# A change to a kernel

A Trainium2 kernel in raw Bass. Each change is traced through the code before it is run; then its result is given, and at the end why.

## The inputs

From the reference program:

~~~python
kernel_name = 'mk_prb_d1_jaxref_r8_0ba156'
~~~

The reference program's inputs, by name, type and shape:

~~~text
L0_attn_X: float32 [2, 1024, 256]
L0_attn_W_in: float32 [256, 768]
L0_attn_b_in: float32 [768]
L0_attn_W_out: float32 [256, 256]
L0_attn_b_out: float32 [256]
L0_attn_gamma: float32 [256]
L0_attn_beta: float32 [256]
L0_ffn_gate_w: float32 [16, 256]
L0_ffn_w_gate: float32 [16, 256, 176]
L0_ffn_w_up: float32 [16, 256, 176]
L0_ffn_w_down: float32 [16, 176, 256]
L0_ffn_sw_gate: float32 [256, 352]
L0_ffn_sw_up: float32 [256, 352]
L0_ffn_sw_down: float32 [352, 256]
~~~

## The kernel

This version passes the check below. Parts that the changes do not touch are left out, as marked.

~~~python
from contextlib import ExitStack
import concourse.bass as bass
from concourse import mybir
P = 128
TOKENS, D, BATCH = 2048, 256, 2
TILES = TOKENS // P
G = 4
GROUPS = TILES // G
TILES_B = TILES // BATCH
DC = D // P
ROT = D // 2
HALF = ROT // 2
E, TOP, CAP = 16, 4, 128
I = 176
# ... lines 15 to 17 left out
VR = D + E
VRK = VR + D
IS = 352
SC = [P, P, IS - 2 * P]
# ... lines 22 to 39 stand in the diff
MIX_BANK = (7, 1, 6, 7, 1, 6, 7, 1, 0, 2, 3, 6, 7, 1, 0, 2)
F32 = mybir.dt.float32
F32R = mybir.dt.float32r
F16 = mybir.dt.float16
BF16 = mybir.dt.bfloat16
I32 = mybir.dt.int32
U32 = mybir.dt.uint32
ALU = mybir.AluOpType
ACT = mybir.ActivationFunctionType
AX = mybir.AxisListType
# ... lines 50 to 53 left out
C_ASEL = C_EXP + E
C_TOK = C_ASEL + SLOT_A
C_SPARE = C_TOK + TILES
C_ALL = C_SPARE + 1
H_TRI = 0
H_ONE = H_TRI + P
# ... lines 60 to 67 stand in the diff
    with ctx:
        def sb(name, shape, dt=F32):
            return ctx.enter_context(nc.sbuf_tensor(name, shape, dt))
        def sem(name):
            return ctx.enter_context(nc.semaphore(name))
        def sems(name, n):
            return [sem(f"{name}{i}") for i in range(n)]
        rows = nc.dram_tensor("rows", (TOKENS + CAP, ROW), F32, kind="Internal").ap()
        ysum = nc.dram_tensor("ysum", (TOKENS + CAP, D), F32, kind="Internal").ap()
        cst, hst = sb("cst", [P, C_ALL]), sb("hst", [P, H_ALL], F16)
        ident = cst[:, C_ID:C_ID + P]
# ... lines 79 to 85 stand in the diff
        one_col, expo = sb("one_col", [P, 1]), sb("expo", [P, G, 2])
        glast, one_row, minus_row = sb("glast", [1, P]), sb("one_row", [1, P]), sb("minus_row", [1, P])
        minus_bet = sb("minus_bet", [P, DC, P])
        wkvr_s = sb("wkvr_s", [P, DC, 2, VRK], F32R)
        sw_s = sb("sw_s", [P, DC, 2, 2 * IS], F32R)
        swd_s = sb("swd_s", [P, 3, 2, D], F32R)
        wqt, wo, aw = sb("wqt", [P, DC, D]), sb("wo", [P, DC, D]), sb("aw", [P, BATCH, DC, D])
        bqc = sb("bqc", [P, DC])
# ... lines 94 to 100 left out
        vr_all = sb("vr_all", [P, TILES, VR])
        st6, mv, rr, vv, nm = sb("st6", [P, G, 6]), sb("mv", [P, TILES, 2]), sb("rr", [P, TILES]), sb("vv", [P, TILES]), sb("nm", [P, TILES])
        pw, s2 = sb("pw", [P, TILES, 2]), sb("s2", [P, TILES])
        nrm, wprod, wtok = sb("nrm", [P, TILES, 2]), sb("wprod", [P, TILES]), sb("wtok", [P, TILES])
        junk = sb("junk", [P, 4, D], BF16)
# ... lines 106 to 113 stand in the diff
        ra, rb = sb("ra", [P, G, E], F16), sb("rb", [P, G, E], F16)
        diag, tb = sb("diag", [P, SLOT_B, E]), sb("tb", [P, SLOT_B])
        spread = sb("spread", [P, SLOT_A, SLOT_B], F16)
        one_junk = sb("one_junk", [P, 1])
        slot_e, idx = sb("slot_e", [P, E]), sb("idx", [P, E], I32)
        xg, eo = sb("xg", [P, G, ROW]), sb("eo", [P, G, D])
# ... lines 120 to 125 left out
        wf = home_b[:, 0:DC * VRK].rearrange("p (c n) -> p c n", c=DC)
        hot = home_b[:, :].bitcast(F16).rearrange("p (k n) -> p k n", k=2)
        n_a, n_b = G * SLOT_A * E, G * SLOT_B * E
        oa = hot[:, :, 0:n_a].rearrange("p k (t n) -> p k t n", t=G)
        oat = hot[:, :, n_a:2 * n_a].rearrange("p k (t n) -> p k t n", t=G)
        ob = hot[:, :, 2 * n_a:2 * n_a + n_b].rearrange("p k (t n) -> p k t n", t=G)
        ph = home_b[:, :].rearrange("p (j n) -> p j n", j=4)
        w_flat = wgu[:, :, :, :].rearrange("p j c n -> p (j c n)")
# ... lines 134 to 140 stand in the diff
        def f(ap):
            return ap.bitcast(F32)
        x_in = sems("x_in", len(LOADS))
        id_in, cst_in, gb_in, vr_in, kq_in, sw_in, gr_in, mix_in, trg_in = (
            sem(n) for n in ("id_in", "cst_in", "gb_in", "vr_in", "kq_in", "sw_in", "gr_in", "mix_in", "trg_in"))
        zero_set, ones_set, table_set, pads_saved, ysum_set, xn_saved, wd_saved = (
            sem(n) for n in ("zero_set", "ones_set", "table_set", "pads_saved", "ysum_set", "xn_saved", "wd_saved"))
        ew_in, gath = sems("ew_in", G), sems("gath", G)
        bn_done, ag_done, ve_done, rr_done, vv_done, v2_done, v2_pool, pow_done, first_done, norm_done = (
            sem(n) for n in ("bn_done", "ag_done", "ve_done", "rr_done", "vv_done", "v2_done", "v2_pool", "pow_done", "first_done", "norm_done"))
        gl_done, sv_done, wf_done, whi_done, wlo_done, klo_done, bq_done, bqc_done, wq_done = (
            sem(n) for n in ("gl_done", "sv_done", "wf_done", "whi_done", "wlo_done", "klo_done", "bq_done", "bqc_done", "wq_done"))
# ... lines 153 to 162 stand in the diff
            sem(n) for n in ("xt_e", "xgt_done", "gu_done", "silu_done", "mid_done", "d_done", "eo_done", "scat_done"))
        sh_done, sg_done, sm_done, hi_m, lo_m, dn_done, kept = (
            sem(n) for n in ("sh_done", "sg_done", "sm_done", "hi_m", "lo_m", "dn_done", "kept"))
        vsq_done, ksq_done, wp_done, w_done, prod_done, tab_done, acc_done = (
            sem(n) for n in ("vsq_done", "ksq_done", "wp_done", "w_done", "prod_done", "tab_done", "acc_done"))
        red_done, cs_done, comb_done, acol_done, aw_done, m_done, m_hi, m_lo = (
            sem(n) for n in ("red_done", "cs_done", "comb_done", "acol_done", "aw_done", "m_done", "m_hi", "m_lo"))
        s2_done, att_done, half_done, ot_pool, ot_dve = (
            sem(n) for n in ("s2_done", "att_done", "half_done", "ot_pool", "ot_dve"))
        y_in, out_sent = sems("y_in", GROUPS), sems("out_sent", 2 * GROUPS)
# ... lines 173 to 180 left out
        def load_of(t):
            return next(k for k, (a, b) in enumerate(LOADS) if a <= t < b)
# ... lines 183 to 190 left out
        def _(sp):
            def load_x(k):
                a, b = LOADS[k]
                sp.dma_start(x_all[:, a:b, :], x_v[:, a:b, :]).then_inc(x_in[k], 16)
# ... lines 195 to 204 left out
            load_x(0)
            sp.dma_start(wi[:, :, 0:VR], w_v[:, :, 0:VR]).then_inc(vr_in, 16)
# ... lines 207 to 215 stand in the diff
            sp.dma_start(swd[:, 0:2, :], sw_d[0:2 * P, :].rearrange("(c p) n -> p c n", p=P)).then_inc(sw_in, 16)
            sp.dma_start(swd[0:SC[2], 2, :], sw_d[2 * P:IS, :]).then_inc(sw_in, 16)
            sp.dma_start(wqt[:, :, :], wq_t.rearrange("(c p) n -> p c n", p=P)).then_inc(gr_in, 16)
            sp.dma_start(gam_b, gam_row.partition_broadcast(P)).then_inc(gr_in, 16)
# ... lines 220 to 256 left out
        def _(pool):
            pool.memset(acc[:, :, :], 0.0).then_inc(zero_set, 1)
            pool.memset(minus_bet[:, :, :], 0.0).then_inc(ones_set, 1)
# ... lines 260 to 271 stand in the diff
                pool.wait_ge(v2_pool, 3 * k - 1)
                nc.gpsimd.tensor_scalar(pw[:, a:b, 0], vv[:, a:b], 1.0, EPS, ALU.mult, ALU.add).then_inc(v2_pool, 1)
                pool.wait_ge(v2_pool, 3 * k)
                nc.gpsimd.tensor_tensor(xn_all[:, a:b, INV:RSTD + 1:RSTD - INV], pw[:, a:b, :], expo[:, 0:b - a, :], ALU.pow).then_inc(pow_done, 1)
                pool.wait_ge(pow_done, k + 2)
                for t in range(a, b):
                    nc.gpsimd.tensor_scalar(sh[:, t, :], x_all[:, t, :], nm[:, t:t + 1], xn_all[:, t, RSTD:RSTD + 1],
                                            ALU.add, ALU.mult).then_inc(norm_done, 1)
# ... lines 280 to 299 stand in the diff
            for c in range(DC):
# ... lines 301 to 313 stand in the diff
                nc.gpsimd.indirect_dma_start(out=xg[:, e % G, :], out_offset=None, in_=rows,
                                             in_offset=bass.IndirectOffsetOnAxis(ap=idx[:, e:e + 1], axis=0)).then_inc(gath[e % G], 16)
            def scatter(e):
                pool.wait_ge(eo_done, e + 1)
                if e:
                    pool.wait_ge(scat_done, 16 * e)
                nc.gpsimd.indirect_dma_start(out=ysum, out_offset=bass.IndirectOffsetOnAxis(ap=idx[:, e:e + 1], axis=0),
                                             in_=eo[:, e % G, :], in_offset=None, compute_op=ALU.add).then_inc(scat_done, 16)
            def weights(k):
                a, b = G * k, G * k + G
                pool.wait_ge(vsq_done, b)
                pool.wait_ge(ksq_done, b)
                nc.gpsimd.tensor_tensor(wprod[:, a:b], nrm[:, a:b, 0], nrm[:, a:b, 1], ALU.mult).then_inc(wp_done, 1)
                pool.wait_ge(wp_done, k + 1)
                nc.gpsimd.tensor_tensor(wtok[:, a:b], wprod[:, a:b], expo[:, :, 1], ALU.pow).then_inc(w_done, 1)
            def rotate(i):
                j = i % 4
                pool.wait_ge(prod_done, 2 * i + 2)
# ... lines 332 to 344 stand in the diff
                if e in WEIGHTS:
                    weights(WEIGHTS[e])
# ... lines 347 to 353 left out
            def add_y(t):
                pool.wait_ge(y_in[t // G], 16)
                nc.gpsimd.tensor_tensor(sh[:, t, :], sh[:, t, :], yin[:, t, :], ALU.add).then_inc(ot_pool, 1)
# ... lines 357 to 365 left out
        @block.scalar
        def _(act):
# ... lines 368 to 374 stand in the diff
                nc.scalar.activation(wkvr_s[:, cs_, 0, n], wf[:, cs_, n], ACT.Copy).then_inc(whi_done, 1)
            def hi_one(t):
                act.wait_ge(t_done, t + 1)
                nc.scalar.activation(xt_all[:, t, 0, :, :], bank[t][:, 0:D].rearrange("p (c n) -> p c n", c=DC), ACT.Copy).then_inc(hi_done, 1)
# ... lines 379 to 382 left out
            def keep_values(t):
                act.wait_ge(vr_done, t + 1)
                nc.scalar.activation(vr_all[:, t, :], bank[2 + t % 2][:, 0:VR], ACT.Copy).then_inc(v_kept, 1)
            def keep_keys(i):
                act.wait_ge(k_done, i + 1)
                nc.scalar.activation(k_all[:, i, :], bank[4 + i % 2][:, 0:D], ACT.Copy).then_inc(k_kept, 1)
            def tokens_of(g):
# ... lines 390 to 396 stand in the diff
                act.wait_ge(exs_done, b // G)
                nc.scalar.activation(ex[:, a:b, :], ex[:, a:b, :], ACT.Exp).then_inc(exp_done, 1)
            def square(t, keys):
                if t >= 2:
                    act.wait_ge(ksq_done if keys else vsq_done, t - 1)
                if keys:
                    nc.scalar.activation(junk[:, t % 2, :], k_all[:, t, :], ACT.Square, accum_out=nrm[:, t, 0:1]).then_inc(ksq_done, 1)
                else:
# ... lines 405 to 421 stand in the diff
                    nc.scalar.activation(swd_s[:, 0:2, 0, :], swd[:, 0:2, :], ACT.Copy).then_inc(sw_hi, 1)
                    nc.scalar.activation(swd_s[0:SC[2], 2, 0, :], swd[0:SC[2], 2, :], ACT.Copy).then_inc(sw_hi, 1)
                if t in (8, 10):
                    c = (t - 8) // 2
                    act.wait_ge(swf_done, c + 1)
# ... lines 427 to 436 stand in the diff
                g, c = q // 3, q % 3
                n, k = SC[c], q % 2
                if q >= 2:
                    act.wait_ge(sm_done, q - 1)
                act.wait_ge(sh_done, q + 1)
                nc.scalar.activation(sg[0:n, k, :], bank[pair][0:n, :], ACT.Silu).then_inc(sg_done, 1)
            def shared_hi(q):
                g, c = q // 3, q % 3
                n, k = SC[c], q % 2
                act.wait_ge(sm_done, q + 1)
# ... lines 447 to 461 left out
            def weigh(e):
# ... lines 463 to 466 left out
                nc.scalar.activation(eo[:, j, :], bank[5][:, 0:D], ACT.Copy, scale=xg[:, j, D + e:D + e + 1]).then_inc(eo_done, 1)
# ... lines 468 to 513 left out
                act.dma_start(out_v[:, t:t + 2, :], sh[:, t:t + 2, :]).then_inc(out_sent[t // 2], 16)
# ... lines 515 to 522 stand in the diff
                    nc.vector.bn_stats(st6[:, t % G, :], x_all[:, t, :]).then_inc(bn_done, 1)
# ... lines 524 to 537 stand in the diff
                nc.vector.tensor_scalar(pw[:, a:b, 0], vv[:, a:b], EPS, None, ALU.add).then_inc(v2_done, 1)
                dve.wait_ge(pow_done, 1)
                for t in range(a, b):
                    nc.vector.tensor_scalar(sh[:, t, :], x_all[:, t, :], mv[:, t, 0:1], xn_all[:, t, RSTD:RSTD + 1],
                                            ALU.subtract, ALU.mult).then_inc(first_done, 1)
            def lo_one(t):
                dve.wait_ge(hi_done, t + 1)
                nc.vector.tensor_tensor(xt_all[:, t, 1, :, :], bank[t][:, 0:D].rearrange("p (c n) -> p c n", c=DC),
                                        f(xt_all[:, t, 0, :, :]), ALU.subtract).then_inc(lo_done, 1)
            def lo_pair(u):
                dve.wait_ge(hi_done, u + 2)
                pair = slice(2 * u, 2 * u + 2)
                nc.vector.tensor_tensor(xt_all[:, pair, 1, :, :].rearrange("p t c n -> p t (c n)"),
                                        bank[(u + 1) % 2][:, :].rearrange("p (t n) -> p t n", t=2),
# ... lines 552 to 574 stand in the diff
                dve.wait_ge(rank_done, g + 1)
                if g:
                    dve.wait_ge(hot_done, 2 * g)
                nc.vector.tensor_scalar(ra[:, :, :], cols, ROUND, -ROUND, ALU.add, ALU.add).then_inc(ra_done, 1)
                dve.wait_ge(ra_done, g + 1)
                nc.vector.tensor_tensor(rb[:, :, :], cols, ra[:, :, :], ALU.subtract).then_inc(rb_done, 1)
                if g == 0:
                    dve.wait_ge(klo_done, 1)
                if g >= 2:
# ... lines 584 to 591 stand in the diff
            def weights(a, b, k):
                n = b - a
                dve.wait_ge(exp_done, k + 1)
                dve.wait_ge(mask_done, b // G)
                nc.vector.tensor_tensor(em[:, 0:n, :], ex[:, a:b, :], mask16[:, a:b, :], ALU.mult).then_inc(wd_chain, 1)
                nc.vector.tensor_reduce(zsum[:, a:b], ex[:, a:b, :], axis=AX.X, op=ALU.add).then_inc(wd_chain, 1)
                dve.wait_ge(wd_chain, 5 * k + 1)
                nc.vector.tensor_reduce(esum[:, a:b], em[:, 0:n, :], axis=AX.X, op=ALU.add).then_inc(wd_chain, 1)
                dve.wait_ge(wd_chain, 5 * k + 3)
                nc.vector.scalar_tensor_tensor(esum[:, a:b], zsum[:, a:b], 1e-20, esum[:, a:b], ALU.mult, ALU.add).then_inc(wd_chain, 1)
                dve.wait_ge(wd_chain, 5 * k + 4)
                nc.vector.reciprocal(einv[:, a:b], esum[:, a:b]).then_inc(wd_chain, 1)
                dve.wait_ge(wd_chain, 5 * k + 5)
                nc.vector.tensor_tensor(wd[:, a:b, :], em[:, 0:n, :], einv[:, a:b].unsqueeze(2).to_broadcast([P, n, E]), ALU.mult).then_inc(wd_done, 1)
            def key_weights():
                dve.wait_ge(kq_in, 16)
# ... lines 608 to 617 stand in the diff
            nc.vector.scalar_tensor_tensor(wf[:, 1, 0:D], wi[:, 1, 0:D], gam[:, 1:2], bank[6][:, 0:D], ALU.mult, ALU.subtract).then_inc(wf_done, 1)
# ... lines 619 to 640 stand in the diff
                if t % G == G - 1:
# ... lines 642 to 647 stand in the diff
                                    cst[:, C_EXP:C_EXP + E].unsqueeze(1).to_broadcast([P, SLOT_B, E]), ALU.mult).then_inc(tb_chain, 1)
            dve.wait_ge(tb_chain, 1)
            nc.vector.tensor_reduce(tb[:, :], diag[:, :, :], axis=AX.X, op=ALU.add).then_inc(tb_chain, 1)
            dve.wait_ge(tb_chain, 2)
            nc.vector.tensor_tensor(spread[:, :, :], tb[:, :].unsqueeze(1).to_broadcast([P, SLOT_A, SLOT_B]),
                                    cst[:, C_ASEL:C_ASEL + SLOT_A].unsqueeze(2).to_broadcast([P, SLOT_A, SLOT_B]), ALU.mult).then_inc(spread_done, 1)
            dve.wait_ge(slot_done, 1)
            nc.vector.tensor_scalar(slot_e[:, :], bank[6][:, 256:256 + E], 0.0, cst[:, C_SPARE:C_SPARE + 1], ALU.is_equal, ALU.mult).then_inc(tb_chain, 1)
            dve.wait_ge(tb_chain, 3)
            nc.vector.scalar_tensor_tensor(idx[:, :], bank[6][:, 256:256 + E], -1.0, slot_e[:, :], ALU.add, ALU.add).then_inc(idx_done, 1)
            def shared_mid(q, pair):
# ... lines 659 to 662 left out
                nc.vector.tensor_tensor(smid[0:n, k, :], sg[0:n, k, :], bank[pair + 1][0:n, :], ALU.mult).then_inc(sm_done, 1)
            def shared_lo(q):
                n, k = SC[q % 3], q % 2
                dve.wait_ge(hi_m, q + 1)
                nc.vector.tensor_tensor(smid_s[0:n, q % 3, 1, :], smid[0:n, k, :], f(smid_s[0:n, q % 3, 0, :]), ALU.subtract).then_inc(lo_m, 1)
            def keep(n):
                g, q = FILL[n][1], FILL[n][2]
                dve.wait_ge(xn_saved, 16 * GROUPS)
                dve.wait_ge(dn_done, 2 * g + q + 1)
                pair = slice(g * G + 2 * q, g * G + 2 * q + 2)
                nc.vector.tensor_tensor(sh[:, pair, :], sh[:, pair, :], bank[unit_bank(n)][:, :].rearrange("p (j n) -> p j n", j=2), ALU.add).then_inc(kept, 1)
# ... lines 674 to 765 left out
        def _(pe):
# ... lines 767 to 769 left out
            def last_row(dst, n, cols):
                return nc.tensor.matmul(dst, glast[:, :], wi[0:1, 0, cols], start=True, stop=n)
            def last_row_and_bias(k, dst, cols):
                last_row(dst, False, cols)
                for c in range(DC):
                    nc.tensor.matmul(dst, minus_bet[:, c, :], wi[:, c, cols], start=False, stop=False)
# ... lines 776 to 782 stand in the diff
                last.then_inc(bq_done, 1)
# ... lines 784 to 797 left out
            def values(t):
# ... lines 799 to 801 left out
                for k, c in enumerate((1, 0)):
                    if t == 0:
                        pe.wait_ge(wlo_done, k + 1)
                    last = mm3(bank[2 + t % 2][:, 0:VR], xt_all[:, t, 0, c, :], xt_all[:, t, 1, c, :], wkvr_s[:, c, 0, 0:VR], wkvr_s[:, c, 1, 0:VR],
                               c == 1, c == 0)
                last.then_inc(vr_done, 1)
# ... lines 808 to 814 stand in the diff
                    last = mm3(bank[4 + i % 2][:, 0:D], xt_all[:, i, 0, c, :], xt_all[:, i, 1, c, :], wkvr_s[:, c, 0, VR:VRK], wkvr_s[:, c, 1, VR:VRK],
                               c == 0, c == DC - 1)
                last.then_inc(k_done, 1)
            def rank(g):
                if g == 0:
                    pe.wait_ge(wf_done, 5)
                    nc.tensor.matmul(bank[7][:, 0:TILES * E], one16[0:1, :], hst[0:1, H_OFF:H_OFF + 1].to_broadcast([1, TILES * E]), start=True, stop=True)
                else:
                    pe.wait_ge(rb_done, g)
                pe.wait_ge(mask_done, g + 1)
                last = nc.tensor.matmul(bank[7][:, G * E * g:G * E * (g + 1)], tri16, mask16[:, G * g:G * g + G, :].rearrange("p t e -> p (t e)"),
                                        start=False, stop=True, skip_group_check=True)
                for t in range(G * g, min(G * g + G, TILES - 1)):
                    n = TILES - 1 - t
                    last = nc.tensor.matmul(bank[7][:, (t + 1) * E:TILES * E].rearrange("p (t e) -> p t e", e=E), one16,
                                            mask16[:, t:t + 1, :].to_broadcast([P, n, E]), start=False, stop=True, skip_group_check=True)
                last.then_inc(rank_done, 1)
            def table(g):
# ... lines 833 to 843 stand in the diff
            nc.tensor.matmul(bank[6][:, D:VR], one_row[:, :], wi[0:1, 0, D:VR], start=True, stop=True).then_inc(sv_done, 1)
            last_row_and_bias(0, bank[4][:, 0:D], slice(0, D))
# ... lines 846 to 867 stand in the diff
                n = SC[c]
# ... lines 869 to 887 left out
            def unit(n):
                if n >= 2 and n < E:
                    kind, g, c = FILL[n - 2]
                    if kind == "S":
                        pe.wait_ge(sm_done, 3 * g + c + 1)
# ... lines 893 to 907 left out
            def gate_up(e):
                j, k = e % G, e % 2
                pe.wait_ge(ew_in[j], 48 * (e // G + 1))
                if e >= 2:
                    pe.wait_ge(mid_done, 2 * (e - 1))
                pe.wait_ge(xgt_done, e + 1)
                for q, (lo_, n) in enumerate(((0, P), (P, P), (2 * P, UP2 + I2))):
                    for c in range(DC):
                        last = nc.tensor.matmul(bank[k][0:n, q * P:(q + 1) * P], wgu[:, j, c, lo_:lo_ + n], xgt[:, k, c, :], start=c == 0, stop=c == DC - 1)
                last.then_inc(gu_done, 1)
            def down(e):
# ... lines 919 to 922 left out
                else:
                    pe.wait_ge(eo_done, e)
# ... lines 925 to 932 left out
            def combine(b, e):
                pe.wait_ge(cs_done, b + 1)
                pe.wait_ge(eo_done, e)
                nc.tensor.matmul(bank[5][:, 4:5], cst[:, C_C0:C_C0 + P], cs[:, b, 0:1], start=True, stop=False)
                nc.tensor.matmul(bank[5][:, 4:5], cst[:, C_C2:C_C2 + P], cs[:, b, 2:3], start=False, stop=False)
                nc.tensor.matmul(bank[5][:, 4:5], cst[:, C_C2:C_C2 + P], cs[:, b, 3:4], start=False, stop=True).then_inc(comb_done, 1)
            def mixing(b, c):
# ... lines 940 to 946 stand in the diff
                if c == 0:
                    last = nc.tensor.matmul(dst, ident[0:1, :], bout_row[:, :], start=False, stop=True)
                last.then_inc(m_done, 1)
            def mixed(t):
                b, dst = t // TILES_B, bank[MIX_BANK[t]][:, 0:D]
# ... lines 952 to 955 left out
                for d in range(DC):
                    last = mm3(dst, xt_all[:, t, 0, d, :], xt_all[:, t, 1, d, :], m_s[:, b, d, 0, :], m_s[:, b, d, 1, :], d == 0, d == DC - 1)
# ... lines 958 to 965 stand in the diff
            shared_half(0, 0, 0)
# ... lines 967 to 969 left out
            pe.wait_ge(v_kept, TILES)
# ... lines 971 to 988 stand in the diff
                if e == 0:
                    pe.wait_ge(idx_done, 1)
                if e == 1:
                    pe.wait_ge(sm_done, 2)
# ... lines 993 to 1003 left out
            pe.wait_ge(sm_done, 11)
# ... lines 1005 to 1010 left out
            pe.wait_ge(eo_done, E)
            unit(17)
            for t in range(2 * G, TILES):
                if t == 2 * G:
                    pe.wait_ge(sm_done, 12)
                mixed(t)
def kernel(L0_attn_X, L0_attn_W_in, L0_attn_b_in, L0_attn_W_out, L0_attn_b_out, L0_attn_gamma, L0_attn_beta,
# ... lines 1018 to 1046 left out
    halfs = np.zeros((P, H_ALL), np.float16)
    halfs[:, H_TRI:H_TRI + P] = (p[:, None] < p[None, :]) / 16 - 64 * np.eye(P)
    halfs[:, H_ONE:H_ONE + P] = 1 / 16
# ... lines 1050 to 1056 stand in the diff
        "bias": np.concatenate([b_in[v_cols], b_in[k_cols], b_in[q_cols]])[None, :], "b_out": np.asarray(L0_attn_b_out)[None, :],
        "wq_t": w_in[turned, :][:, q_cols].T, "w_out": np.asarray(L0_attn_W_out)[order, :],
        "gb": np.concatenate([a.reshape(DC, P).T for a in (gamma, beta)], axis=1), "gam_row": gamma,
# ... lines 1060 to 1072 left out
~~~

## The check

Each version is built for the chip and then run in the instruction-level simulator with its race detector on. The run must end, and the outputs must be finite and agree with the reference within bounds. A version can fail by a data race, a semaphore race, a deadlock, NaN or inf, wrong values, a read of memory that it has not written, or a refusal by the build. The simulator fills memory that was never written with NaN and refuses most reads of bytes that still belong to an earlier tile.

## Change 1, to the kernel above

~~~diff
--- before.py
+++ after.py
@@ -22,18 +22,21 @@
 ROW = D + E
 SLOT_A, SLOT_B = 8, 16
 EPS = 1e-5
-WARM_UP = 7
+WARM_UP = 4
 XW = D + 2
 INV, RSTD = 0, D + 1
 RANK_OFF = 64 - 15 / 32
 ROUND = 12582912.0
 LOADS = ((0, 2), (2, 4), (4, 8), (8, 12), (12, 16))
-KEY_STEPS = ((),) * 5 + ((0,), (1,), (2,), (3, 4), (5,), (6,), (7, 8), (9,), (10,), (11, 12), (13,))
+ROOTS = ((0, 2), (2, 4), (4, 6), (6, 8), (8, 12), (12, 16))
+KEY_STEPS = ((),) * 2 + ((0,), ()) + tuple((t - 3,) for t in range(4, TILES))
+KEYS_IN = 13
+CHOSEN, NO_LOGIT = -3e38, 3e38
 FILL = (("S", 0, 2), ("D", 0, 0), ("D", 0, 1), ("S", 1, 0), ("S", 1, 1), ("S", 1, 2), ("D", 1, 0), ("D", 1, 1),
         ("S", 2, 0), ("S", 2, 1), ("S", 2, 2), ("D", 2, 0), ("D", 2, 1), ("S", 3, 0), ("S", 3, 1), ("S", 3, 2),
         ("D", 3, 0), ("D", 3, 1))
 KEYS = ((), (0,), (1,), (2, 3), (4,), (5,), (6, 7), (8,), (9,), (10, 11), (12,), (13,), (14, 15), (), (), ())
-SUMS = {8: 0, 14: 1}
+SUMS = {9: 0, 14: 1}
 M_BANK = ((5, 5), (4, 0))
 SQUARES = ("K0 K1 K2 K3", "K4 K5 K6", "K7 V8 V9", "V10 V11", "K8 K9", "K10 K11", "V12 V13 V14", "V15 K12 K13", "K14 K15") + ("",) * 7
 WEIGHTS = {1: 0, 3: 1, 6: 2, 9: 3}
@@ -60,8 +63,7 @@
 H_EXP = H_ONE + P
 H_IB = H_EXP + E
 H_IA = H_IB + SLOT_B * E
-H_IK = H_IA + SLOT_A * E
-H_OFF = H_IK + E * TOP
+H_OFF = H_IA + SLOT_A * E
 H_ALL = H_OFF + 1
 def layer(nc, x, w_in, bias, b_out, wq_t, w_out, gb, gam_row, w_gu, w_dn, sw_gu, sw_last, sw_d, trig, consts, halfs, out):
     ctx = ExitStack()
@@ -79,7 +81,6 @@
         tri16, one16, exp16 = hst[:, H_TRI:H_TRI + P], hst[:, H_ONE:H_ONE + P], hst[:, H_EXP:H_EXP + E]
         iota_b = hst[:, H_IB:H_IB + SLOT_B * E].rearrange("p (b e) -> p b e", e=E)
         iota_a = hst[:, H_IA:H_IA + SLOT_A * E].rearrange("p (a e) -> p a e", e=E)
-        iota_k = hst[:, H_IK:H_IK + E * TOP].rearrange("p (e k) -> p e k", k=TOP)
         gb_cols = sb("gb_cols", [P, 2 * DC])
         gam, bet = gb_cols[:, 0:DC], gb_cols[:, DC:2 * DC]
         bout_row = sb("bout_row", [1, D])
@@ -106,8 +107,7 @@
         acc = sb("acc", [P, BATCH, 2 * D])
         zero = acc[:, :, :].rearrange("p b n -> p (b n)")[:, 0:ROW]
         cs, acol = sb("cs", [P, BATCH, 4]), sb("acol", [P, BATCH, DC])
-        mx, ix = sb("mx", [P, TILES, 8]), sb("ix", [P, TILES, 8], U32)
-        ixf, eq = sb("ixf", [P, G, TOP], F16), sb("eq", [P, G, E, TOP], F16)
+        mx, left = sb("mx", [P, TILES, TOP + 8]), sb("left", [P, TILES, E])
         mask16 = sb("mask16", [P, TILES, E], F16)
         ex, em, wd = sb("ex", [P, TILES, E]), sb("em", [P, 3 * G, E]), sb("wd", [P, TILES, E])
         zsum, esum, einv = sb("zsum", [P, TILES]), sb("esum", [P, TILES]), sb("einv", [P, TILES])
@@ -134,7 +134,7 @@
         sw = w_flat[:, 0:4 * IS].rearrange("p (c n) -> p c n", c=DC)
         sw_b = w_flat[:, 4 * IS:6 * IS]
         swd = w_flat[:, 6 * IS:6 * IS + 3 * D].rearrange("p (c n) -> p c n", c=3)
-        gam_b = xg[:, :, :].rearrange("p j n -> p (j n)")[:, 0:D]
+        gam_b = eo[:, G - 1, :]
         bin_row = eo[:, :, :].rearrange("p j n -> p (j n)")[0:1, 0:3 * D]
         m_s = wkvr_s[:, :, :, :].rearrange("p c h n -> p (c h n)")[:, 0:BATCH * DC * 2 * D].rearrange("p (b c h n) -> p b c h n", b=BATCH, c=DC, h=2)
         bank = [ctx.enter_context(nc.psum_tensor(f"bank{i}", [P, 512], F32)) for i in range(8)]
@@ -153,10 +153,10 @@
         swf_done, sw_hi, sw_lo = sem("swf_done"), sem("sw_hi"), sem("sw_lo")
         t_done, hi_done, lo_done, vr_done, v_kept, k_done, k_kept = (
             sem(n) for n in ("t_done", "hi_done", "lo_done", "vr_done", "v_kept", "k_done", "k_kept"))
-        mx_done, ix_done, top_done, mask_done, exs_done, exp_done = (
-            sem(n) for n in ("mx_done", "ix_done", "top_done", "mask_done", "exs_done", "exp_done"))
-        rank_done, ra_done, rb_done, hot_done, oat_done, table_done = (
-            sem(n) for n in ("rank_done", "ra_done", "rb_done", "hot_done", "oat_done", "table_done"))
+        mx_done, left_done, mask_done, exs_done, exp_done = (
+            sem(n) for n in ("mx_done", "left_done", "mask_done", "exs_done", "exp_done"))
+        rank_done, ra_done, rb_done, hot_done, oat_done, oat_pool, table_done = (
+            sem(n) for n in ("rank_done", "ra_done", "rb_done", "hot_done", "oat_done", "oat_pool", "table_done"))
         wd_chain, wd_done, tb_chain, spread_done, slot_done, idx_done = (
             sem(n) for n in ("wd_chain", "wd_done", "tb_chain", "spread_done", "slot_done", "idx_done"))
         xt_e, xgt_done, gu_done, silu_done, mid_done, d_done, eo_done, scat_done = (
@@ -207,9 +207,9 @@
             load_x(1)
             sp.dma_start(wi[:, :, VR:VRK + D], w_v[:, :, VR:VRK + D]).then_inc(kq_in, 16)
             load_x(2)
+            load_x(3)
             sp.dma_start(cst[:, P:C_ALL], consts[:, P:C_ALL]).then_inc(cst_in, 16)
             sp.dma_start(hst[:, :], halfs).then_inc(cst_in, 16)
-            load_x(3)
             load_x(4)
             sp.dma_start(sw[:, :, :], sw_gu.rearrange("(c p) n -> p c n", p=P)).then_inc(sw_in, 16)
             sp.dma_start(sw_b[:, :], sw_last.partition_broadcast(P)).then_inc(sw_in, 16)
@@ -260,12 +260,13 @@
             pool.memset(minus_row[:, :], 0.0).then_inc(ones_set, 1)
             pool.memset(one_row[:, :], 1.0).then_inc(ones_set, 1)
             pool.memset(one_col[:, :], 1.0).then_inc(ones_set, 1)
+            pool.memset(mx[:, :, 0:TOP], NO_LOGIT).then_inc(ones_set, 1)
             pool.memset(expo[:, :, 0], 0.5).then_inc(ones_set, 1)
             pool.memset(expo[:, :, 1], -0.5).then_inc(ones_set, 1)
-            pool.wait_ge(ones_set, 6)
+            pool.wait_ge(ones_set, 7)
             pool.memset(minus_row[:, 0:1], -1.0).then_inc(ones_set, 1)
             def spread_of(k):
-                a, b = LOADS[k]
+                a, b = ROOTS[k]
                 pool.wait_ge(rr_done, k + 1)
                 nc.gpsimd.tensor_tensor(vv[:, a:b], mv[:, a:b, 1], rr[:, a:b], ALU.mult).then_inc(v2_pool, 1)
                 nc.gpsimd.tensor_scalar(nm[:, a:b], mv[:, a:b, 0], -1.0, 0.0, ALU.mult, ALU.add).then_inc(v2_pool, 1)
@@ -280,20 +281,21 @@
             pool.wait_ge(gb_in, 32)
             nc.gpsimd.tensor_copy(glast[:, :], gam[0:1, 0:1].to_broadcast([1, P])).then_inc(gl_done, 1)
             nc.gpsimd.tensor_scalar(minus_bet[:, :, 0], bet, -1.0, 0.0, ALU.mult, ALU.add).then_inc(gl_done, 1)
-            a, b = LOADS[0]
+            a, b = ROOTS[0]
             pool.wait_ge(ve_done, 1)
             nc.gpsimd.tensor_tensor(xn_all[:, a:b, RSTD], pw[:, a:b, 1], expo[:, 0:b - a, 1], ALU.pow).then_inc(pow_done, 1)
             pool.wait_ge(v2_done, 1)
             nc.gpsimd.tensor_tensor(xn_all[:, a:b, INV], pw[:, a:b, 0], expo[:, 0:b - a, 0], ALU.pow).then_inc(pow_done, 1)
             spread_of(1)
+            pool.wait_ge(whi_done, 3)
+            nc.gpsimd.tensor_tensor(wkvr_s[:, :, 1, VR:VRK], wf[:, :, VR:VRK], f(wkvr_s[:, :, 0, VR:VRK]), ALU.subtract).then_inc(klo_done, 1)
             spread_of(2)
+            spread_of(3)
             pool.wait_ge(sw_in, 64)
             nc.gpsimd.tensor_tensor(sw[:, 0, :], sw[:, 0, :], sw_b[:, :], ALU.subtract).then_inc(swf_done, 1)
-            pool.wait_ge(whi_done, 3)
-            nc.gpsimd.tensor_tensor(wkvr_s[:, :, 1, VR:VRK], wf[:, :, VR:VRK], f(wkvr_s[:, :, 0, VR:VRK]), ALU.subtract).then_inc(klo_done, 1)
-            spread_of(3)
+            spread_of(4)
             nc.gpsimd.tensor_tensor(sw[:, 1, :], sw[:, 1, :], sw_b[:, :], ALU.subtract).then_inc(swf_done, 1)
-            spread_of(4)
+            spread_of(5)
             pool.wait_ge(sw_hi, 2)
             nc.gpsimd.tensor_tensor(swd_s[:, 0:2, 1, :], swd[:, 0:2, :], f(swd_s[:, 0:2, 0, :]), ALU.subtract).then_inc(sw_lo, 1)
             nc.gpsimd.tensor_tensor(swd_s[0:SC[2], 2, 1, :], swd[0:SC[2], 2, :], f(swd_s[0:SC[2], 2, 0, :]), ALU.subtract).then_inc(sw_lo, 1)
@@ -301,13 +303,22 @@
                 pool.wait_ge(sw_hi, 3 + c)
                 for n in (slice(0, IS), slice(IS, 2 * IS)):
                     nc.gpsimd.tensor_tensor(sw_s[:, c, 1, n], sw[:, c, n], f(sw_s[:, c, 0, n]), ALU.subtract).then_inc(sw_lo, 1)
-            pool.wait_ge(gr_in, 32)
-            nc.gpsimd.tensor_tensor(wqt[:, :, :], wqt[:, :, :], gam_b.unsqueeze(1).to_broadcast([P, DC, D]), ALU.mult).then_inc(wq_done, 1)
-            pool.wait_ge(wq_done, 1)
-            nc.gpsimd.tensor_tensor(wqt[:, :, 1:D], wqt[:, :, 1:D], wqt[:, :, 0:1].to_broadcast([P, DC, D - 1]), ALU.subtract).then_inc(wq_done, 1)
-            pool.wait_ge(wq_done, 2)
-            pool.wait_ge(bqc_done, 1)
-            nc.gpsimd.tensor_copy(wqt[:, :, 0], bqc[:, :]).then_inc(wq_done, 1)
+            def tokens_half(g):
+                pool.wait_ge(hot_done, 2 * g + 1)
+                pool.wait_ge(table_done, g - 1)
+                for j in (2, 3):
+                    t = G * g + j
+                    nc.gpsimd.tensor_scalar(oat[:, g % 2, j, :], oa[:, g % 2, j, :], cst[:, C_TOK + t:C_TOK + t + 1], 0.0, ALU.mult, ALU.add).then_inc(oat_pool, 1)
+            tokens_half(2)
+            tokens_half(3)
+            def query_weights():
+                pool.wait_ge(gr_in, 32)
+                nc.gpsimd.tensor_tensor(wqt[:, :, :], wqt[:, :, :], gam_b.unsqueeze(1).to_broadcast([P, DC, D]), ALU.mult).then_inc(wq_done, 1)
+                pool.wait_ge(wq_done, 1)
+                nc.gpsimd.tensor_tensor(wqt[:, :, 1:D], wqt[:, :, 1:D], wqt[:, :, 0:1].to_broadcast([P, DC, D - 1]), ALU.subtract).then_inc(wq_done, 1)
+                pool.wait_ge(wq_done, 2)
+                pool.wait_ge(bqc_done, 1)
+                nc.gpsimd.tensor_copy(wqt[:, :, 0], bqc[:, :]).then_inc(wq_done, 1)
             def gather(e):
                 if e >= G:
                     pool.wait_ge(eo_done, e - G + 1)
@@ -332,13 +343,13 @@
                 pxy = ph[:, j, :].rearrange("p (a n) -> p a n", n=ROT)[:, 0:4:3, :]
                 nc.gpsimd.tensor_tensor(ph[:, j, D:2 * D].rearrange("p (a n) -> p a n", a=2), pxy,
                                         trg[:, i % TILES_B, :].rearrange("p (a n) -> p a n", a=2), ALU.mult).then_inc(tab_done, 1)
-            pool.wait_ge(wq_done, 3)
             pool.wait_ge(xn_saved, 16 * GROUPS)
             pool.wait_ge(pads_saved, 32)
             pool.wait_ge(idx_done, 1)
             pool.wait_ge(wd_saved, 32)
             for e in range(3):
                 gather(e)
+            query_weights()
             pool.wait_ge(ysum_set, 16)
             pool.wait_ge(trg_in, 16)
             for e in range(E):
@@ -368,7 +379,7 @@
             act.dma_start(gb_cols[:, :], gb).then_inc(gb_in, 16)
             act.dma_start(bin_row, bias).then_inc(gb_in, 16)
             act.dma_start(cst[:, 0:P], consts[:, 0:P]).then_inc(id_in, 16)
-            act.wait_ge(ones_set, 6)
+            act.wait_ge(ones_set, 7)
             nc.scalar.activation(one_junk[:, :], one_col[:, :], ACT.Exp).then_inc(table_set, 1)
             def weights_hi(k, cs_, n, after):
                 act.wait_ge(wf_done, after)
@@ -390,7 +401,7 @@
                 act.wait_ge(hot_done, 2 * g + 1)
                 if g >= 2:
                     act.wait_ge(table_done, g - 1)
-                for j in range(G):
+                for j in range(G if g < 2 else 2):
                     t = G * g + j
                     nc.scalar.activation(oat[:, g % 2, j, :], oa[:, g % 2, j, :], ACT.Copy, scale=cst[:, C_TOK + t:C_TOK + t + 1]).then_inc(oat_done, 1)
             def exps(a, b, k):
@@ -405,17 +416,22 @@
                     nc.scalar.activation(junk[:, 2 + t % 2, :], vr_all[:, t, 0:D], ACT.Square, accum_out=nrm[:, t, 1:2]).then_inc(vsq_done, 1)
             hi_one(0)
             weights_hi(0, 1, slice(0, VR), 2)
+            hi_one(1)
             weights_hi(1, 0, slice(0, VR), 3)
-            hi_one(1)
             for t in range(TILES):
                 keep_values(t)
+                if t == 0:
+                    weights_hi(2, slice(0, DC), slice(VR, VRK), 5)
+                if t == 2:
+                    keep_keys(0)
                 if t % 2 == 0 and t // 2 + 1 < TILES // 2:
                     hi_pair(t // 2 + 1)
-                if t == 3:
-                    weights_hi(2, slice(0, DC), slice(VR, VRK), 5)
-                for i in KEY_STEPS[t]:
+                if t == TILES - 1:
+                    tokens_of(2)
+                    exps(3 * G, TILES, 1)
+                for i in KEY_STEPS[t] if t != 2 else ():
                     keep_keys(i)
-                if t in (7, 11, 15):
+                if t in (7, 11):
                     tokens_of((t - 7) // 4)
                 if t == 6:
                     act.wait_ge(sw_in, 64)
@@ -427,10 +443,10 @@
                     nc.scalar.activation(sw_s[:, c, 0, :], sw[:, c, :], ACT.Copy).then_inc(sw_hi, 1)
                 if t == 12:
                     exps(0, 3 * G, 0)
-            exps(3 * G, TILES, 1)
+            keep_keys(KEYS_IN)
             tokens_of(3)
-            keep_keys(TILES - 2)
-            keep_keys(TILES - 1)
+            for i in range(KEYS_IN + 1, TILES):
+                keep_keys(i)
             act.wait_ge(table_set, 1)
             nc.scalar.activation(one_junk[:, :], one_col[:, :], ACT.Silu).then_inc(table_set, 1)
             def shared(q, pair):
@@ -515,8 +531,8 @@
         @block.vector
         def _(dve):
             def stats(a, b):
-                k = load_of(a)
-                dve.wait_ge(x_in[k], 16)
+                k = next(k for k, (m, n) in enumerate(ROOTS) if m <= a < n)
+                dve.wait_ge(x_in[load_of(a)], 16)
                 if a:
                     dve.wait_ge(ag_done, a)
                 for t in range(a, b):
@@ -524,14 +540,14 @@
                 dve.wait_ge(bn_done, b)
                 for t in range(a, b):
                     nc.vector.bn_aggr(mv[:, t, :], st6[:, t % G, :]).then_inc(ag_done, 1)
-                if b == LOADS[k][1]:
-                    a = LOADS[k][0]
+                if b == ROOTS[k][1]:
+                    a = ROOTS[k][0]
                     dve.wait_ge(ag_done, b)
                     nc.vector.tensor_scalar(pw[:, a:b, 1], mv[:, a:b, 1], EPS, None, ALU.add).then_inc(ve_done, 1)
                     dve.wait_ge(ve_done, k + 1)
                     nc.vector.reciprocal(rr[:, a:b], pw[:, a:b, 1]).then_inc(rr_done, 1)
             def first_tiles():
-                a, b = LOADS[0]
+                a, b = ROOTS[0]
                 dve.wait_ge(rr_done, 1)
                 nc.vector.tensor_tensor(vv[:, a:b], mv[:, a:b, 1], rr[:, a:b], ALU.mult).then_inc(vv_done, 1)
                 dve.wait_ge(vv_done, 1)
@@ -552,23 +568,22 @@
                                         f(xt_all[:, pair, 0, :, :]).rearrange("p t c n -> p t (c n)"), ALU.subtract).then_inc(lo_done, 1)
             def largest(t):
                 dve.wait_ge(v_kept, t + 1)
-                nc.vector.max(mx[:, t, :], vr_all[:, t, D:VR]).then_inc(mx_done, 1)
+                if t == 0:
+                    dve.wait_ge(ones_set, 7)
+                nc.vector.max(mx[:, t, TOP:TOP + 8], vr_all[:, t, D:VR]).then_inc(mx_done, 1)
                 dve.wait_ge(mx_done, t + 1)
-                nc.vector.max_index(ix[:, t, :], mx[:, t, :], vr_all[:, t, D:VR]).then_inc(ix_done, 1)
+                if t == TILES - 1:
+                    below_top(GROUPS - 1)
+                nc.vector.match_replace(left[:, t, :], mx[:, t, 0:8], vr_all[:, t, D:VR], CHOSEN).then_inc(left_done, 1)
             def below_top(g):
                 grp = slice(G * g, G * g + G)
-                nc.vector.tensor_tensor(ex[:, grp, :], vr_all[:, grp, D:VR], mx[:, grp, 0:1].to_broadcast([P, G, E]), ALU.subtract).then_inc(exs_done, 1)
+                nc.vector.tensor_tensor(ex[:, grp, :], vr_all[:, grp, D:VR], mx[:, grp, TOP:TOP + 1].to_broadcast([P, G, E]), ALU.subtract).then_inc(exs_done, 1)
             def choose(g):
                 grp = slice(G * g, G * g + G)
-                dve.wait_ge(ix_done, G * g + G)
-                nc.vector.tensor_copy(ixf[:, :, :], ix[:, grp, 0:TOP]).then_inc(top_done, 1)
-                dve.wait_ge(top_done, 2 * g + 1)
-                nc.vector.tensor_tensor(eq[:, :, :, :], ixf[:, :, :].unsqueeze(2).to_broadcast([P, G, E, TOP]),
-                                        iota_k.unsqueeze(1).to_broadcast([P, G, E, TOP]), ALU.is_equal).then_inc(top_done, 1)
-                dve.wait_ge(top_done, 2 * g + 2)
-                with nc.allow_low_precision("a sum of four zeros and ones"):
-                    nc.vector.tensor_reduce(mask16[:, grp, :], eq[:, :, :, :], axis=AX.X, op=ALU.add).then_inc(mask_done, 1)
-                below_top(g)
+                if g < GROUPS - 1:
+                    below_top(g)
+                dve.wait_ge(left_done, G * g + G)
+                nc.vector.tensor_tensor(mask16[:, grp, :], left[:, grp, :], vr_all[:, grp, D:VR], ALU.not_equal).then_inc(mask_done, 1)
             def one_hots(g):
                 k = g % 2
                 cols = bank[7][:, G * E * g:G * E * (g + 1)].rearrange("p (t e) -> p t e", e=E)
@@ -584,8 +599,6 @@
                     dve.wait_ge(table_done, g - 1)
                 nc.vector.tensor_tensor(oa[:, k, :, :].rearrange("p t (a e) -> p t a e", e=E), ra[:, :, :].unsqueeze(2).to_broadcast([P, G, SLOT_A, E]),
                                         iota_a.unsqueeze(1).to_broadcast([P, G, SLOT_A, E]), ALU.is_equal).then_inc(hot_done, 1)
-                if g == GROUPS - 1:
-                    weights(3 * G, TILES, 1)
                 dve.wait_ge(rb_done, g + 1)
                 nc.vector.tensor_tensor(ob[:, k, :, :].rearrange("p t (b e) -> p t b e", e=E), rb[:, :, :].unsqueeze(2).to_broadcast([P, G, SLOT_B, E]),
                                         iota_b.unsqueeze(1).to_broadcast([P, G, SLOT_B, E]), ALU.is_equal).then_inc(hot_done, 1)
@@ -608,10 +621,9 @@
                 dve.wait_ge(sv_done, 4)
                 for c, b in ((1, 5), (0, 7)):
                     nc.vector.scalar_tensor_tensor(wf[:, c, VR:VRK], wi[:, c, VR:VRK], gam[:, c:c + 1], bank[b][:, 0:D], ALU.mult, ALU.subtract).then_inc(wf_done, 1)
-                dve.wait_ge(bq_done, 1)
-                nc.vector.tensor_copy(bqc[:, :], bank[5][:, D:D + DC]).then_inc(bqc_done, 1)
             stats(0, 2)
             first_tiles()
+            stats(2, 4)
             dve.wait_ge(gb_in, 32)
             dve.wait_ge(vr_in, 16)
             dve.wait_ge(sv_done, 1)
@@ -619,22 +631,23 @@
             nc.vector.tensor_tensor(wf[:, :, D:VR], wi[:, :, D:VR], bank[6][:, D:VR].unsqueeze(1).to_broadcast([P, DC, E]), ALU.subtract).then_inc(wf_done, 1)
             dve.wait_ge(sv_done, 2)
             nc.vector.scalar_tensor_tensor(wf[:, 0, 0:D], wi[:, 0, 0:D], gam[:, 0:1], bank[4][:, 0:D], ALU.mult, ALU.subtract).then_inc(wf_done, 1)
-            lo_one(0)
             for k, c in enumerate((1, 0)):
+                lo_one(k)
                 dve.wait_ge(whi_done, k + 1)
                 nc.vector.tensor_tensor(wkvr_s[:, c, 1, 0:VR], wf[:, c, 0:VR], f(wkvr_s[:, c, 0, 0:VR]), ALU.subtract).then_inc(wlo_done, 1)
-            lo_one(1)
-            stats(2, 4)
-            stats(4, 8)
+            key_weights()
+            stats(4, 6)
             for t in range(TILES):
                 largest(t)
                 if t % 2 == 0 and t // 2 + 1 < TILES // 2:
                     lo_pair(t // 2 + 1)
                 if t == 2:
-                    key_weights()
+                    dve.wait_ge(bq_done, 1)
+                    nc.vector.tensor_copy(bqc[:, :], bank[6][:, 2 * G * E:2 * G * E + DC]).then_inc(bqc_done, 1)
+                if t == 3:
                     dve.wait_ge(cst_in, 32)
-                if t in (1, 2, 4, 5):
-                    a = (8, 10, 12, 14)[(1, 2, 4, 5).index(t)]
+                if t in (1, 3, 4, 6, 7):
+                    a = (6, 8, 10, 12, 14)[(1, 3, 4, 6, 7).index(t)]
                     stats(a, a + 2)
                 if t in (6, 10, 14):
                     one_hots((t - 6) // 4)
@@ -642,6 +655,7 @@
                     choose(t // G)
                 if t == 13:
                     weights(0, 3 * G, 0)
+            weights(3 * G, TILES, 1)
             one_hots(3)
             dve.wait_ge(table_done, GROUPS)
             nc.vector.tensor_tensor(diag[:, :, :], bank[6][:, 0:E * SLOT_B].rearrange("p (b e) -> p b e", e=E),
@@ -776,7 +790,7 @@
                 nc.tensor.matmul(dst, minus_row[:, :], bin_row[:, k * D:(k + 1) * D], start=False, stop=True).then_inc(sv_done, 1)
             def query_bias():
                 for c in range(DC):
-                    dst = bank[5][:, D + c:D + c + 1]
+                    dst = bank[6][:, 2 * G * E + c:2 * G * E + c + 1]
                     for k in range(DC):
                         nc.tensor.matmul(dst, wi[:, k, VRK + c * P:VRK + (c + 1) * P], bet[:, k:k + 1], start=k == 0, stop=False)
                     last = nc.tensor.matmul(dst, bin_row[:, 2 * D + c * P:2 * D + (c + 1) * P], one_row[0:1, 0:1], start=False, stop=True)
@@ -808,7 +822,6 @@
             def keys(i):
                 if i == 0:
                     pe.wait_ge(klo_done, 1)
-                    pe.wait_ge(bqc_done, 1)
                 if i >= 2:
                     pe.wait_ge(k_kept, i - 1)
                 for c in range(DC):
@@ -833,11 +846,16 @@
                 pe.wait_ge(hot_done, 2 * g + 2)
                 for j in range(G):
                     t = G * g + j
-                    pe.wait_ge(oat_done, t + 1)
+                    if g < 2:
+                        pe.wait_ge(oat_done, t + 1)
+                    elif j < 2:
+                        pe.wait_ge(oat_done, 2 * G + 2 * (g - 2) + j + 1)
+                    else:
+                        pe.wait_ge(oat_pool, 2 * (g - 2) + j - 1)
                     last = nc.tensor.matmul(bank[6][:, 0:E * SLOT_B], oat[:, g % 2, j, :], ob[:, g % 2, j, :], start=t == 0, stop=t == TILES - 1)
                 last.then_inc(table_done, 1)
             pe.wait_ge(gb_in, 32)
-            pe.wait_ge(ones_set, 7)
+            pe.wait_ge(ones_set, 8)
             pe.wait_ge(gl_done, 2)
             pe.wait_ge(vr_in, 16)
             last_row(bank[6][:, 0:D], True, slice(0, D))
@@ -846,22 +864,24 @@
             pe.wait_ge(id_in, 16)
             turn_one(0)
             turn_one(1)
+            pe.wait_ge(kq_in, 16)
+            last_row(bank[5][:, 0:D], True, slice(VR, VRK)).then_inc(sv_done, 1)
+            last_row_and_bias(1, bank[7][:, 0:D], slice(VR, VRK))
             for t in range(TILES):
                 if t in (6, 10, 14):
                     rank((t - 6) // 4)
                 if t in (9, 13):
-                    pe.wait_ge(wf_done, 3)
+                    if t == 9:
+                        pe.wait_ge(bqc_done, 1)
                     table((t - 9) // 4)
                 values(t)
+                if t == 2:
+                    keys(0)
                 if t % 2 == 0 and t // 2 + 1 < TILES // 2:
                     turn_pair(t // 2 + 1)
-                if t == 0:
-                    pe.wait_ge(kq_in, 16)
+                if t == 1:
                     query_bias()
-                if t == 1:
-                    last_row(bank[5][:, 0:D], True, slice(VR, VRK)).then_inc(sv_done, 1)
-                    last_row_and_bias(1, bank[7][:, 0:D], slice(VR, VRK))
-                for i in KEY_STEPS[t]:
+                for i in KEY_STEPS[t] if t != 2 else ():
                     keys(i)
             def shared_half(q, pair, k):
                 g, c = q // 3, q % 3
@@ -940,7 +960,7 @@
                 pe.wait_ge(aw_done, DC * (b + 1))
                 pe.wait_ge(wq_done, 3)
                 if b == 0:
-                    pe.wait_ge(eo_done, 9 + c)
+                    pe.wait_ge(eo_done, 10 + c)
                 dst = bank[M_BANK[b][c]][:, 0:D]
                 for k in range(DC):
                     last = nc.tensor.matmul(dst, wqt[:, k, c * P:(c + 1) * P], aw[:, b, k, :], start=k == 0, stop=k == DC - 1 and c > 0)
@@ -958,8 +978,8 @@
                 last.then_inc(att_done, 1)
             table(2)
             rank(3)
-            keys(TILES - 2)
-            keys(TILES - 1)
+            for i in range(KEYS_IN, TILES):
+                keys(i)
             table(3)
             pe.wait_ge(lo_done, los_of(TILES - 1))
             pe.wait_ge(sw_lo, 6)
@@ -971,18 +991,20 @@
             shared(1, 2)
             turn_rows(0)
             for e in range(E):
+                if e == 0:
+                    pe.wait_ge(sm_done, 1)
+                    gate_up(0)
                 if e + 1 < E:
                     turn_rows(e + 1)
-                if e == 0:
-                    pe.wait_ge(sm_done, 1)
-                gate_up(e)
+                if e:
+                    gate_up(e)
                 if e in SUMS:
                     reduce_tokens(SUMS[e], e)
                 if e - 1 in SUMS:
                     pe.wait_ge(acol_done, 2 * SUMS[e - 1] + 2)
-                if e == 10:
+                if e == 11:
                     pe.wait_ge(m_lo, 1)
-                if e == 11:
+                if e == 12:
                     pe.wait_ge(m_lo, 2)
                 if e:
                     down(e - 1)
@@ -1050,7 +1072,6 @@
     halfs[:, H_EXP:H_EXP + E] = (p[:, None] % E) == np.arange(E)[None, :]
     halfs[:, H_IB:H_IB + SLOT_B * E] = np.repeat(np.arange(SLOT_B) / 16 - 15 / 32, E)[None, :]
     halfs[:, H_IA:H_IA + SLOT_A * E] = np.repeat(np.arange(SLOT_A), E)[None, :]
-    halfs[:, H_IK:H_IK + E * TOP] = np.repeat(np.arange(E), TOP)[None, :]
     halfs[:, H_OFF] = 16 * RANK_OFF
     ins = {
         "x": L0_attn_X, "w_in": w_vrkq[turned, :],
~~~

### Trace

1. The diff in order.
- Constants: `WARM_UP` 7 to 4; `ROOTS` (six ranges) for statistics; new `KEY_STEPS`, `KEYS_IN = 13`; `SUMS` {9, 14}; `H_IK` dropped from `hst`.
- Tiles: `ix`, `ixf`, `eq` removed; `mx` becomes 12 wide; `left` added; `gam_b` moves from `xg` to `eo[:, G-1, :]`.
- Semaphores: `left_done`, `oat_pool` added; `ix_done`, `top_done` removed.
- SP: `load_x(3)` before the `cst`/`hst` loads.
- Pool: memset of `mx`; `ones_set` counts; five `spread_of`; `klo_done` earlier; `tokens_half`; `query_weights` after three gathers.
- ACT: order of `weights_hi`, keys, tokens and exps.
- DVE: top-4 by `match_replace`; key weights before the loop; `bqc` from bank 6 at t=2.
- PE: key rows earlier, `query_bias` into bank 6 at t=1, table waits split, expert loop order and thresholds.

2. `ones_set`. The old count was six before `minus_row[:, 0:1]`; the memset of `mx[:, :, 0:TOP]` makes seven, and `pool.wait_ge(ones_set, 7)` precedes the eighth. ACT waits for 7, PE for 8. `largest(0)` waits for 7. All increments are Pool's, and 7 can be met only by the first seven. The counts hold.

3. Top-4. `max` writes columns 4..11 of `mx[:, t]`; `match_replace` reads 0:8, that is four values of 3e38 and the four largest logits. Is column 0:4 written? Yes, behind step 2's wait. The 3e38 entries match no logit; the four logits become -3e38 in `left`. `choose` waits `left_done, G*g+G` and `not_equal` gives 1.0 exactly at four places; ties take separate occurrences or equal-count entries. The `mx_done` self-wait stands between `max` and its readers, as the Trainium skill's Vector engine page demands of a same-engine read-after-write. At t=15 `below_top(3)` runs after `mx_done` 16; `exs_done` reaches 3 after `choose(2)` and 4 there. `exps` waits 12//4=3 and 16//4=4. Consistent.

4. `ROOTS`. DVE calls `stats` for (0,2),(2,4),(4,6),(6,8),(8,10),(10,12),(12,14),(14,16), the last five at t=1,3,4,6,7. Ends 2,4,6,8,12,16 give `rr_done` 1..6. `x_in[load_of(4)]` and `load_of(6)` both name load 2. `spread_of(1)`: `v2_pool` 2, then 3, then `pow_done` 3; `spread_of(5)`: 14, 15, 7. The five trips match. Norms remain counted per tile. The hidden users of `norm_done` are left out.

5. Start-up order, as a possible deadlock. PE: rows into banks 6 and 4, `turn_one(0)`, `turn_one(1)`, then bank 5 and 7 rows (`sv_done` 4), then `values(0)`. ACT: `hi_one(0)`, high weights after `wf_done` 2, `hi_one(1)`, after `wf_done` 3. DVE: `lo_one(0)`, `whi_done` 1, `lo_one(1)`, `whi_done` 2, then `key_weights` with `sv_done` 4. PE's value matmuls need `wlo_done`, which precedes key weights. ACT's `weights_hi(2, ...)` at t=0 needs `wf_done` 5, given before DVE's loop. Pool's `klo` needs `whi_done` 3; `spread_of(1)` is already ahead of it. `spread_of(2)` behind it serves `turn_pair(2)`, which follows `keys(0)` on PE at t=2; ACT matches with `keep_keys(0)` before `hi_pair(2)`. No cycle appears.

6. PSUM reuse. `keys(1)` writes bank 5, read by `key_weights`: `keys(0)` waited `klo_done`, which follows `wf_done` 5. Bank 7: `rank(0)` waits `wf_done` 5. Bank 4's reader was `wf_done` 3, earlier. `query_bias` writes bank 6 columns 128 and 129 after `values(1)`; the old readers of bank 6 are `wf_done` 1 and 2, behind `wlo_done`. Its second `start` clears bits, not data, as the PSUM page states, so column 128 keeps its finished sum. `bqc` is copied from bank 6 at t=2 after `bq_done`; `table(0)` waits `bqc_done`. The removed `wf_done` 3 in front of table is covered by `rank(0)`'s 5. No collision is left.

7. `hst` on PE. The DVE wait `cst_in, 32` moves to t=3, before `choose(0)` at the same t. `mask_done` 1 therefore carries it to `rank(0)`. The first use remains behind the loads.

8. Keys. PE runs key 0 at t=2, then t-3 for 4..15, giving 1..12; 13, 14, 15 follow `rank(3)`. ACT keeps 0 at t=2, 1..12 likewise, 13 before `tokens_of(3)`, then 14, 15. `keys(14)` needs `k_kept` 13, from key 12 after `exps`; `keys(15)` needs 14, given before ACT waits `hot_done` 7. `hot_done` 7 needs `rank_done` 4, which PE issued before those keys. It runs.

9. Token products. For g=2 ACT makes j=0,1: `oat_done` 9, 10; Pool makes j=2,3: `oat_pool` 1, 2. PE waits `2*G + 2*(g-2) + j + 1` = 9, 10 and `2*(g-2)+j-1` = 1, 2. For g=3: 11, 12 and 3, 4. Reuse of `oat` waits `table_done` 1 and 2 on both engines. Operands are SBUF, legal for Pool; token numbers up to 2048 fit fp16. `tokens_half(3)` waits `hot_done` 7, whose `rank(3)` follows `table(2)`, fed by `tokens_half(2)`. DVE's `weights(3*G, TILES, 1)` before `one_hots(3)` needs `exp_done` 2: ACT's exps at t=15 need only `exs_done` 4 and tokens of g=2. Neither order closes a loop.

10. `gam_b`. `bin_row` uses `eo` slots 0..2 of partition 0; `gam_b` uses slot 3, disjoint. Could `weigh(3)` overwrite it before the multiply? `gather(3)` is issued on Pool after `query_weights` waits `wq_done` 2, and expert 3's result needs that gather's data. Gathers 0..2 write `xg`, no longer `gam_b`, so dropping the early `wq_done` wait loses nothing. `mixing` still waits `wq_done` 3.

11. Expert loop. `gate_up(0)` precedes `turn_rows(1)`; it needs `xgt_done` 1, which follows `turn_rows(0)`, and `sm_done` 1, kept in front. The body of `turn_rows` is left out, but its result for expert 1 is not needed by `gate_up(0)`.

12. Mixing shift. `SUMS` moves 8 to 9; `mixing(0, c)` waits 10+c; `m_lo` waits move to e=11 and 12. If called at e=10 and 11 after `down(e-1)`, `eo_done` 10 and 11 can arrive, and the next `down` waits for the evacuated bank 5. All thresholds shift by one together. The call sites, and ACT's and DVE's matching steps, are left out; the printed `e - 1 in SUMS` is keyed to the dictionary.

13. Space and names. `mx` +256, `left` +1024, `ix` -512, `ixf` -32, `eq` -512, `hst` -128: about +96 bytes per partition, with no total available. `H_OFF` and `H_ALL` follow the shrunken table on both sides. Printed uses of removed names are gone. The use of `WARM_UP` is left out.

14. Weighing. No printed line gives a fault; the residue lies in the unseen mixing call sites and the space total. The riskiest new access is `gam_b` in `eo[:, G-1, :]`, closed by `pool.wait_ge(wq_done, 2)` ahead of `gather(3)`. The forecast is that the version will pass.

Verdict before the run: it passes the check (chance of passing: 81 in 100).

### Result

The version failed with a data race.

~~~text
RaceCondition: Single-core race (core 0)
READ(hst) without proper synchronization with prior op WRITE(hst) that updates cst_in to 32, but this READ only waited on cst_in >= 0. The prior op is SDMA packets on HWDGE queue of SP (qSPDynamicHW) engines 0,1,2,3,4,5,6,7,8,9,10,11,12,13,14,15 (#7 on engine 0).
Prior Instruction I-59 :  SP DMACopy out=[dt.float16@hst_set:[[657, 128], [1, 657]]] in=[dt.float16@in_halfs_set:[[657, 128], [1, 657]]] queue=qSPDynamicHW mode=Copy oob_is_err=True cce_op=AluOpType.bypass single_packet=False ant_dge_precooked=True  update:S[cst_in]+=16
Current Instruction I-1683 :  PE Matmult wait:S[wf_done]>=5 out=[dt.float32@bank7_set:[[512, 128], [1, 256]]] in=[dt.float16@hst_set+656:[[657, 1], [0, 256]], dt.float16@hst_set+128:[[657, 1], [1, 128]]] start_tensor_calc=True stop_tensor_calc=True tile_size=(32, 128) tile_position=(0, 0) 
~~~

## Trying a fix

The message sets the PE read of `hst` (I-1683) against the SP load of `halfs` (I-59), which brings `cst_in` to 32. The reader's own wait is `wf_done` 5; offset 656 is `H_OFF`, so it is the first matmul of `rank(0)`. It stands before `pe.wait_ge(mask_done, g + 1)`, so step 7's cover comes too late. `wf_done` 5 now precedes DVE's `cst_in` wait at t=3. Before, `keys(0)` waited `klo_done`, behind Pool's `sw_in` 64, and `bqc_done`, behind `stats(8, 10)` on a load issued after `halfs`; either likely supplied the order. The change moved `klo_done` and `load_x(3)` ahead and dropped the `bqc_done` wait. PE needs both `cst_in` loads before this matmul. A direct wait there leaves the new order intact. Other printed `cst` and `hst` readers stand behind `mask_done` or `hot_done`.

~~~diff
--- before.py
+++ after.py
@@ -832,4 +832,5 @@
                 if g == 0:
                     pe.wait_ge(wf_done, 5)
+                    pe.wait_ge(cst_in, 32)
                     nc.tensor.matmul(bank[7][:, 0:TILES * E], one16[0:1, :], hst[0:1, H_OFF:H_OFF + 1].to_broadcast([1, TILES * E]), start=True, stop=True)
                 else:
~~~

Count 32 needs both loads complete, so the `H_OFF` and `one16` reads of `rank(0)` follow the write. SP issues those loads without a printed dependence on `rank(0)`, and DVE's `choose(0)` already needs the same count, so no new deadlock is expected. No tile or increment is added. The main risk is a second fault hidden so far, in the late token products, the mixing call sites or the space total. Chance of passing: 73 in 100.

The patched version passed the check.

The run confirms that the direct wait closes the race and that no second fault the check can detect was behind it; the patched version was not run on a chip. It is a cure, gives up no part of the change, and only holds PE's first offset matmul until both loads land. Moving the `mask_done` wait above that matmul would also order it. "Other printed `cst` and `hst` readers stand behind `mask_done` or `hot_done`" is too broad: DVE's readers follow its own `cst_in` wait, `combine` waits `cs_done`, and the `ident` columns come with `id_in`. "`wf_done` 5 now precedes DVE's `cst_in` wait" names no difference: the old `key_weights()` at t=2 also stood before that wait.

## Why change 1 failed

A read of a tile that SP loads needs a wait, direct or carried by other waits, for the full count of that load, or of a later SP DMA whose increments land after the first one's writes on every engine that moves the bytes read. The Trainium skill's DMA page states that a semaphore increment lands after every earlier write of its SDMA engine. With all 16 engines, a full `x_in[3]` thus implied the earlier-queued `hst`, and the old `key_weights()` followed the `stats(8, 10)` that waited for it, so `wf_done` 5 itself carried the order. The change queues `load_x(3)` before `halfs` and calls `key_weights()` before DVE's loop, so `wf_done` 5 no longer carries it.

On a chip the read is equally unordered, and the DMA page makes the full semaphore count the sign of landed data. Stale offsets are possible, though the load would usually land first (not run).

The trace in hindsight. Step 7 went wrong: "`mask_done` 1 therefore carries it to `rank(0)`. The first use remains behind the loads." It took the `mask_done` wait for the head of the function; only the `tri16` and later `one16` reads are covered. Step 6 had even used the `wf_done` 5 wait, for bank 7, without asking what else the matmul reads. Step 14's "No printed line gives a fault" is false for the same reason, since the body of `rank` is printed, and the riskiest access was this one and not `gam_b`.

Step 1 listed "`load_x(3)` before the `cst`/`hst` loads", yet no later step asked which reader had relied on the old queue order. Step 5 followed the earlier `klo_done` for deadlock alone, not for what its old place behind `sw_in` had carried. The byte figures of step 13 and the counts of step 9 recount correctly.

To carry over. When DMA loads are reordered or the producer behind a semaphore is moved ahead of a load wait, take each reader of the loaded tile, the first instruction of a function included, and trace a wait that reaches the load's full count, or that of a later DMA of the same queue which implies it on every engine that moves the bytes read, before that very instruction.
